# A change to a kernel

A Trainium2 kernel in raw Bass. Each change is traced through the code before it is run; then its result is given, and at the end why.

## The inputs

From the reference program:

~~~python
kernel_name = 'mk_flamingo_gated_d2_seqx_r4_70f2af'
~~~

The reference program's inputs, by name, type and shape:

~~~text
x: float32 [4, 512, 256]
ctx_1024: float32 [4, 64, 256]
mask_1x1xSxS2_ik0: int32 [1, 1, 512, 64]
g_xattn: float32 [2]
g_ffn: float32 [2]
L0_xattn_Wq: float32 [256, 256]
L0_xattn_Wk: float32 [256, 256]
L0_xattn_Wv: float32 [256, 256]
L0_xattn_Wo: float32 [256, 256]
L0_ffn_Wr: float32 [256, 8]
L0_ffn_br: float32 [8]
L0_ffn_W1: float32 [8, 256, 1024]
L0_ffn_b1: float32 [8, 1024]
L0_ffn_W2: float32 [8, 1024, 512]
L0_ffn_b2: float32 [8, 512]
L0_ffn_W3: float32 [8, 512, 256]
L0_ffn_b3: float32 [8, 256]
L1_xattn_Wq_w: float32 [256, 256]
L1_xattn_Wq_b: float32 [256]
L1_xattn_Wk_w: float32 [256, 256]
L1_xattn_Wk_b: float32 [256]
L1_xattn_Wv_w: float32 [256, 256]
L1_xattn_Wv_b: float32 [256]
L1_xattn_Wo_w: float32 [256, 256]
L1_xattn_Wo_b: float32 [256]
L1_ffn_gate_w: float32 [2, 256]
L1_ffn_w1: float32 [2, 256, 1024]
L1_ffn_b1: float32 [2, 1024]
L1_ffn_w2: float32 [2, 1024, 256]
L1_ffn_b2: float32 [2, 256]
L1_ffn_sw1: float32 [256, 1024]
L1_ffn_sb1: float32 [1024]
L1_ffn_sw2: float32 [1024, 256]
L1_ffn_sb2: float32 [256]
~~~

## The kernel

This version passes the check below. Parts that the changes do not touch are left out, as marked.

~~~python
import numpy as np
from contextlib import ExitStack
import concourse.bass as bass
from concourse import mybir
F32 = mybir.dt.float32
F32R = mybir.dt.float32r
BF16 = mybir.dt.bfloat16
I32 = mybir.dt.int32
ALU = mybir.AluOpType
ACT = mybir.ActivationFunctionType
AX = mybir.AxisListType
B, S, D = 4, 512, 256
# ... lines 13 to 16 left out
T = B * S
NT = T // P
TB = S // P
# ... lines 20 to 25 left out
SLOT = 256
# ... lines 27 to 37 left out
def mm3(nc, out, wh, wl, xh, xl, start, stop):
    nc.tensor.matmul(out, wh, xh, start=start, stop=False)
    nc.tensor.matmul(out, wh, xl, start=False, stop=False)
    return nc.tensor.matmul(out, wl, xh, start=False, stop=stop)
def layernorm_stats(nc, link, x_tiles, st, mv, var, half, tmp, rstd, shift):
    n = len(x_tiles)
    for i, x in enumerate(x_tiles):
        last = nc.vector.bn_stats(st[:, i, :], x)
    link(last)
    for i in range(n):
        last = nc.vector.bn_aggr(mv[:, i, :], st[:, i, :])
    link(last)
    link(nc.vector.tensor_scalar(var, mv[:, :, 1], EPS, None, ALU.add))
    nc.vector.tensor_scalar(half, mv[:, :, 1], EPS, -0.5, ALU.add, ALU.mult)
    link(nc.vector.tensor_scalar(rstd.bitcast(I32), var.bitcast(I32), 1, None, ALU.logical_shift_right))
    link(nc.vector.tensor_scalar(rstd.bitcast(I32), rstd.bitcast(I32), -1.0, float(RSQRT_SEED), ALU.mult, ALU.add))
    for _ in range(3):
        link(nc.vector.tensor_tensor(tmp, rstd, rstd, ALU.mult))
        link(nc.vector.tensor_tensor(tmp, tmp, half, ALU.mult))
        link(nc.vector.scalar_tensor_tensor(out=rstd, in0=tmp, scalar=1.5, in1=rstd, op0=ALU.add, op1=ALU.mult))
    return nc.vector.scalar_tensor_tensor(out=shift, in0=mv[:, :, 0], scalar=-1.0, in1=rstd, op0=ALU.mult, op1=ALU.mult)
def attention_phase(nc, k, L, io):
    soft = L == 1
    E = E1 if soft else E0
    ctx = ExitStack()
    with ctx:
        def sb(name, shape, dt=F32):
            return ctx.enter_context(nc.sbuf_tensor(f"{name}_{L}", shape, dt))
        def sem(name):
            return ctx.enter_context(nc.semaphore(f"{name}_{L}"))
# ... lines 68 to 79 left out
        qT_hi = sb("qT_hi", [P, 2, C, S], F32R)
        qT_lo = sb("qT_lo", [P, 2, C, S], F32R)
        oT_hi = sb("oT_hi", [P, C, S], F32R)
        oT_lo = sb("oT_lo", [P, C, S], F32R)
        rw = sb("rw", [P, C, E])
        xrT = sb("xrT", [P, C, S]) if not soft else None
        ctx_hi, ctx_lo = (sb(n, [P, C, B, 2, KEYS], F32R) for n in ("ctx_hi", "ctx_lo"))
        if soft:
# ... lines 88 to 91 left out
            bo_hi = sb("bo_hi", [P, D], F32R)
            bo_lo = sb("bo_lo", [P, D], F32R)
            ones_r = sb("ones_r", [P, P], F32R)
# ... lines 95 to 100 left out
            pT = sb("pT", [P, PAIRS, S])
            ctx_raw = sb("ctx_raw", [P, C, B, KEYS])
            den, rden = sb("den", [P, 2, HEADS]), sb("rden", [P, 2, HEADS])
            yg = w_raw[:, 0:2].rearrange("p w c d -> p (w c) d")
        else:
            ctx_raw = sb("ctx_raw", [P, C, B, KEYS])
            br = sb("br", [P, E])
            prob = sb("prob", [P, 3, S])
# ... lines 109 to 113 left out
        n1_ok, t1_done, th1_ok, tl1_ok = (sem(n) for n in ("n1_ok", "t1_done", "th1_ok", "tl1_ok"))
        n2_ok, t2_done, th2_ok, st1_ok, st2_ok = (sem(n) for n in ("n2_ok", "t2_done", "th2_ok", "st1_ok", "st2_ok"))
        q_done, qh_ok, ql_ok = sem("q_done"), sem("qh_ok"), sem("ql_ok")
        s_done, p_ok, pv_done, ol_ok = (sem(n) for n in ("s_done", "p_ok", "pv_done", "ol_ok"))
        y_done, y_used, lg_done, lg_ok = (sem(n) for n in ("y_done", "y_used", "lg_done", "lg_ok"))
        if soft:
            cl_ok, mx_ok, sub_ok, sum_ok, nm_ok, pt_done, pc_ok, oh_ok, rw_ok, tl2_ok, yg_ok = (
                sem(n) for n in ("cl_ok", "mx_ok", "sub_ok", "sum_ok", "nm_ok", "pt_done", "pc_ok", "oh_ok", "rw_ok", "tl2_ok", "yg_ok"))
        else:
            x_ld = [sem(f"x_ld{b}") for b in range(B - 1)]
            x_ld.append(x_ld[-1])
            i_ok, mk_ok, tg_ok, g_ld, z_ok, z_st = (sem(n) for n in ("i_ok", "mk_ok", "tg_ok", "g_ld", "z_ok", "z_st"))
# ... lines 126 to 132 stand in the diff
            if not soft:
                sp.dma_start(k["x"][:, 0:TB, :], io["x"][0]).then_inc(x_ld[0], 16)
                sp.dma_start(ctx_raw[:], io["ctx"]).then_inc(ctx_ld, 16)
                sp.dma_start(w_raw[:], io["wa"][L]).then_inc(w_ld, 16)
                for b in range(1, B):
# ... lines 138 to 140 left out
                sp.dma_start(rw[:], io["rw"][L]).then_inc(c_ld, 16)
# ... lines 142 to 152 left out
            else:
                sp.dma_start(ctx_raw[:], io["ctx"]).then_inc(ctx_ld, 16)
                sp.dma_start(w_raw[:], io["wa"][L]).then_inc(w_ld, 16)
# ... lines 156 to 159 left out
                sp.dma_start(rw[:], io["rw"][L]).then_inc(c_ld, 16)
        @block.gpsimd
        def _(pool):
            if soft:
                def gather(b):
                    if b:
                        pool.wait_ge(st1_ok, b)
                    for i in range(TB):
                        t = b * TB + i
                        pool.indirect_dma_start(out=yg[:, i, :], out_offset=None, in_=k["ys0"],
                                                in_offset=bass.IndirectOffsetOnAxis(ap=k["pos0"][:, t:t + 1], axis=0)).then_inc(yg_ok, 16)
# ... lines 171 to 185 stand in the diff
                                                rden[:, (n - 1) % 2, :, None].to_broadcast([P, HEADS, KEYS]), ALU.mult).then_inc(nm_ok, 1)
            else:
                nc.gpsimd.memset(k["ident"][:], 0.0).then_inc(i_ok, 1)
                nc.gpsimd.memset(k["head_rows"][:], 1.0).then_inc(i_ok, 1)
                nc.gpsimd.memset(k["below"][:], 1.0).then_inc(i_ok, 1)
# ... lines 191 to 204 left out
        def _(act):
            act.wait_ge(ctx_ld, 16)
            nc.scalar.activation(ctx_hi[:], ctx_raw[:, :, :, None, :].to_broadcast([P, C, B, 2, KEYS]), ACT.Copy).then_inc(ctxh_ok, 1)
            act.wait_ge(w_ld, 16)
            for w in range(4):
                nc.scalar.activation(w_hi[:, w], w_raw[:, w], ACT.Copy).then_inc(wh_ok, 1)
            if not soft:
# ... lines 212 to 217 left out
            if soft:
# ... lines 219 to 221 left out
            else:
                last = nc.scalar.activation(kT[:], ps[:, 4:6, 0:B * KEYS], ACT.Copy)
            last.then_inc(kT_ok, 1)
            act.wait_ge(kT_ok, 1)
            if not soft:
                act.wait_ge(mk_ok, 3)
            def spread(c):
                for h in range(HPC):
                    nc.scalar.activation(kz_hi[:, :, c, h * KEYS:(h + 1) * KEYS],
                                         kT[:, c, :].rearrange("p (b n) -> p b n", b=B), ACT.Copy,
                                         scale=k["head_rows"][:, h:h + 1]).then_inc(kzh_ok, 1)
            def input_hi(b):
                act.wait_ge(t1_done, b + 1)
                nc.scalar.activation(k["xT_hi"][:, :, b * S:(b + 1) * S], ps[:, 0:2, :], ACT.Copy).then_inc(th1_ok, 1)
            def q_hi(b):
                act.wait_ge(q_done, b + 1)
                if b >= 2:
                    act.wait_ge(s_done, (TB if soft else PAIRS) * (b - 1))
                if soft:
                    for m in range(C):
                        last = nc.scalar.activation(qT_hi[:, b % 2, m], ps[:, 2 + m, :], ACT.Identity, bias=bq[:, m:m + 1])
                else:
                    last = nc.scalar.activation(qT_hi[:, b % 2], ps[:, 2:4, :], ACT.Copy)
                last.then_inc(qh_ok, 1)
            def norm_1(b):
                act.wait_ge(st1_ok, b + 1)
                if b:
                    act.wait_ge(t1_done, b)
                for i in range(TB):
                    last = nc.scalar.activation(xq[:, i, :], k["x"][:, b * TB + i, :], ACT.Identity,
                                                bias=ln_shift[:, 0, i:i + 1], scale=ln_rstd[:, 0, i:i + 1])
                last.then_inc(n1_ok, 1)
            def norm_2(b):
                act.wait_ge(st2_ok, b + 1)
                for i in range(TB):
                    last = nc.scalar.activation(k["xn"][:, b * TB + i, :], k["x"][:, b * TB + i, :], ACT.Identity,
                                                bias=ln_shift[:, 1, i:i + 1], scale=ln_rstd[:, 1, i:i + 1])
                last.then_inc(n2_ok, 1)
            spread(0)
            if soft:
                norm_1(0)
            input_hi(0)
# ... lines 264 to 269 stand in the diff
                def attend(b, pairs):
                    for j in pairs:
                        n = b * PAIRS + j
                        act.wait_ge(s_done, n + 1)
                        if n >= 3:
                            act.wait_ge(pv_done, n - 2)
                        nc.scalar.activation(prob[:, n % 3, :], ps[:, 4 + n % 2, :], ACT.Sigmoid, scale=SCALE).then_inc(p_ok, 1)
                for s in range(B + 1):
                    if s + 1 < B:
                        input_hi(s + 1)
                    if s < B:
                        attend(s, range(0, PAIRS // 2))
                    if s >= 1:
                        norm_2(s - 1)
                    if s + 1 < B:
                        q_hi(s + 1)
                    if s < B:
                        attend(s, range(PAIRS // 2, PAIRS))
                    if s + 2 < B:
                        norm_1(s + 2)
                    if s >= 1:
                        act.wait_ge(t2_done, s)
                        if s > 1:
                            act.wait_ge(lg_done, s - 1)
                        nc.scalar.activation(xrT[:], ps[:, 0:2, :], ACT.Copy).then_inc(th2_ok, 1)
            else:
                for n in range(TICKS):
                    b, r = divmod(n, TB)
                    if 1 <= n < NT + 1:
                        act.wait_ge(sub_ok, n)
                        nc.scalar.activation(sc[:, (n - 1) % 3], sc[:, (n - 1) % 3], ACT.Exp, scale=SCALE).then_inc(p_ok, 1)
                    if 2 <= n < NT + 2:
                        act.wait_ge(pt_done, n - 1)
                        if (n - 2) % TB == 0 and n > 2:
                            act.wait_ge(pv_done, (n - 2) // TB)
# ... lines 305 to 326 stand in the diff
            def link(ins):
                chain[0] += 1
                ins.then_inc(dve_chain, 1)
                dve.wait_ge(dve_chain, chain[0])
            def statistics(b, kind, done, used):
                if b:
                    dve.wait_ge(used, b)
                layernorm_stats(nc, link, [k["x"][:, t, :] for t in range(b * TB, (b + 1) * TB)], ln_st, ln_mv, ln_var[:],
                                ln_half[:], ln_tmp[:], ln_rstd[:, kind], ln_shift[:, kind]).then_inc(done, 1)
                dve.wait_ge(done, b + 1)
# ... lines 337 to 347 stand in the diff
            def norm_2(b):
                statistics(b, 1, st2_ok, n2_ok)
            def input_lo(b, th, tl):
                dve.wait_ge(th, b + 1)
                nc.vector.tensor_tensor(k["xT_lo"][:, :, b * S:(b + 1) * S], ps[:, 0:2, :],
                                        f32(k["xT_hi"][:, :, b * S:(b + 1) * S]), ALU.subtract).then_inc(tl, 1)
            def q_lo(b):
                dve.wait_ge(qh_ok, b + 1)
                if soft:
                    for m in range(C):
                        last = nc.vector.scalar_tensor_tensor(out=qT_lo[:, b % 2, m], in0=ps[:, 2 + m, :], scalar=bq[:, m:m + 1],
                                                              in1=f32(qT_hi[:, b % 2, m]), op0=ALU.add, op1=ALU.subtract)
                else:
                    last = nc.vector.tensor_tensor(qT_lo[:, b % 2], ps[:, 2:4, :], f32(qT_hi[:, b % 2]), ALU.subtract)
                last.then_inc(ql_ok, 1)
            def output_parts(b, c):
                if b and c == 0:
                    dve.wait_ge(y_done, TB * b)
# ... lines 366 to 371 stand in the diff
                for i in range(TB):
                    n = b * TB + i
                    dve.wait_ge(y_done, n + 1)
                    nc.vector.scalar_tensor_tensor(out=k["x"][:, n, :], in0=ps[:, 2 + n % 2, 0:D], scalar=k["tg"][:, L:L + 1],
                                                   in1=k["x"][:, n, :], op0=ALU.mult, op1=ALU.add).then_inc(y_used, 1)
# ... lines 377 to 383 stand in the diff
                    last = nc.vector.tensor_tensor(k["lg0"][:, b * TB:(b + 1) * TB, :], lg, br[:, None, :].to_broadcast([P, TB, E]), ALU.add)
                last.then_inc(lg_ok, 1)
            def weights_lo(w):
                dve.wait_ge(wh_ok, w + 1)
                nc.vector.tensor_tensor(w_lo[:, w], w_raw[:, w], f32(w_hi[:, w]), ALU.subtract).then_inc(wl_ok, 1)
            def spread_lo(c):
                for h in range(HPC):
                    dve.wait_ge(kzh_ok, c * HPC + h + 1)
                    nc.vector.scalar_tensor_tensor(out=kz_lo[:, :, c, h * KEYS:(h + 1) * KEYS],
                                                   in0=kT[:, c, :].rearrange("p (b n) -> p b n", b=B), scalar=k["head_rows"][:, h:h + 1],
                                                   in1=f32(kz_hi[:, :, c, h * KEYS:(h + 1) * KEYS]),
                                                   op0=ALU.mult, op1=ALU.subtract).then_inc(kzl_ok, 1)
# ... lines 396 to 401 left out
            if not soft:
                norm_1(0)
            weights_lo(WQ)
            weights_lo(WO)
            if soft:
                norm_1(0)
            dve.wait_ge(c_ld, CLD)
            if soft:
                link(nc.vector.tensor_copy(rw_hi[:], rw[:]))
                link(nc.vector.tensor_copy(bo_hi[:], bo[:]))
                link(nc.vector.memset(cap[:, 0, :], 1.0))
                nc.vector.tensor_tensor(rw_lo[:], rw[:], f32(rw_hi[:]), ALU.subtract).then_inc(rw_ok, 1)
                nc.vector.tensor_tensor(bo_lo[:], bo[:], f32(bo_hi[:]), ALU.subtract).then_inc(rw_ok, 1)
                nc.vector.tensor_copy(ones_r[:].rearrange("p (a n) -> p a n", a=2), cap[:, 0:1, :].to_broadcast([P, 2, KEYS])).then_inc(rw_ok, 1)
                dve.wait_ge(rw_ok, 3)
                link(nc.vector.tensor_scalar(cap[:], mask_i[:], 0.0, HUGE - MASKED, ALU.not_equal, ALU.mult))
                link(nc.vector.tensor_scalar(cap[:], cap[:], MASKED, None, ALU.add))
            dve.wait_ge(vz0, 2 if soft else 1)
            for b in range(B):
                dve.wait_ge(vp_done, b + 1)
                src = ps[:, 6 + b % 2, 0:D].rearrange("p (j a d) -> p j a d", a=2, d=HD)
                for a in range(2):
                    r = slice(a * KEYS, (a + 1) * KEYS)
                    if soft:
                        last = nc.vector.tensor_tensor(vz[r, b, :, a * HD:(a + 1) * HD], src[r, :, a, :],
                                                       bv[r, :].rearrange("p (j a d) -> p j a d", a=2, d=HD)[:, :, a, :], ALU.add)
                    else:
                        last = nc.vector.tensor_copy(vz[r, b, :, a * HD:(a + 1) * HD], src[r, :, a, :])
                last.then_inc(vz_ok, 1)
            spread_lo(0)
            input_lo(0, th1_ok, tl1_ok)
# ... lines 433 to 438 stand in the diff
                        input_lo(s + 1, th1_ok, tl1_ok)
                    if s >= 1:
                        norm_2(s - 1)
                    if s < B:
                        output_parts(s, 0)
                    if s + 1 < B:
                        q_lo(s + 1)
                    if s + 2 < B:
                        norm_1(s + 2)
                    if s < B:
                        output_parts(s, 1)
                        residual(s)
                    if s >= 1:
                        logits(s - 1)
            else:
                for n in range(TICKS):
                    b, r = divmod(n, TB)
                    if n < NT:
# ... lines 457 to 465 left out
                        nc.vector.tensor_reduce(top[:, n % 2], sc[:, n % 3], AX.X, ALU.max).then_inc(mx_ok, 1)
                    if 1 <= n < NT + 1:
                        dve.wait_ge(p_ok, n)
                        if n >= 3:
# ... lines 470 to 493 stand in the diff
                pe.wait_ge(n1_ok, b + 1)
                if b:
                    pe.wait_ge(tl1_ok, b)
                if not soft and b >= 3:
                    pe.wait_ge(th2_ok, b - 2)
                for c in range(C):
                    for i in range(TB):
                        last = nc.tensor.transpose(ps[:, c, i * P:(i + 1) * P], xq[:, i, c * P:(c + 1) * P], k["ident"][:])
                last.then_inc(t1_done, 1)
            def q_proj(b):
                pe.wait_ge(tl1_ok, b + 1)
                pe.wait_ge(wl_ok, WQ + 1)
                if b:
                    pe.wait_ge(ql_ok, b)
                if not soft:
                    if b >= 2:
                        pe.wait_ge(y_used, TB * (b - 1))
# ... lines 511 to 517 stand in the diff
                        last = mm3(nc, ps[:, 2 + m, :], w_hi[:, WQ, c, w], w_lo[:, WQ, c, w],
                                   k["xT_hi"][:, c, b * S:(b + 1) * S], k["xT_lo"][:, c, b * S:(b + 1) * S], c == 0, c == C - 1)
                last.then_inc(q_done, 1)
            def project(b):
                pe.wait_ge(ol_ok, (1 if soft else C) * (b + 1))
# ... lines 523 to 538 stand in the diff
                    for i in range(TB):
                        last = nc.tensor.transpose(ps[:, c, i * P:(i + 1) * P], k["xn"][:, b * TB + i, c * P:(c + 1) * P], k["ident"][:])
                last.then_inc(t2_done, 1)
            def logits(b):
                pe.wait_ge(tl2_ok if soft else th2_ok, b + 1)
# ... lines 544 to 550 stand in the diff
                            last = nc.tensor.matmul(o, xrT[:, c, i * P:(i + 1) * P], rw[:, c, :], start=c == 0, stop=c == C - 1)
                last.then_inc(lg_done, 1)
            def attend(b, pairs):
                for j in pairs:
                    n = b * PAIRS + j
                    if j < PAIRS:
# ... lines 557 to 559 left out
                        mm3(nc, ps[:, 4 + n % 2, :], kz_hi[:, b, c, o:o + P], kz_lo[:, b, c, o:o + P],
                            qT_hi[:, b % 2, c], qT_lo[:, b % 2, c], True, True).then_inc(s_done, 1)
                    if j:
                        jj = j - 1
                        pe.wait_ge(p_ok, n)
                        if jj % 4 == 0 and b:
                            pe.wait_ge(ol_ok, C * (b - 1) + jj // 4 + 1)
                        r = 2 * HD * (jj % 4)
                        nc.tensor.matmul(ps[r:r + 2 * HD, 6 + jj // 4, :], vz[:, b, jj, :], prob[:, (n - 1) % 3, :],
                                         start=True, stop=True).then_inc(pv_done, 1)
            def scores(n):
                b, i = divmod(n, TB)
                if i == 0:
                    pe.wait_ge(ql_ok, b + 1)
                if n:
                    pe.wait_ge(cl_ok, n)
                t = slice(i * P, (i + 1) * P)
                for c in range(C):
                    last = mm3(nc, ps[:, 6 + c, :], qT_hi[:, b % 2, c, t], qT_lo[:, b % 2, c, t],
                               kz_hi[:, b, c, :], kz_lo[:, b, c, :], True, True)
                last.then_inc(s_done, 1)
# ... lines 581 to 583 left out
                    pe.wait_ge(pc_ok, n)
                for j in range(PAIRS):
                    last = nc.tensor.transpose(ps[:, 4 + j // 4, (j % 4) * P:(j % 4 + 1) * P],
                                               sc[:, n % 3, 2 * j:2 * j + 2, :].rearrange("p h n -> p (h n)"), k["ident"][:])
                last.then_inc(pt_done, 1)
# ... lines 589 to 597 stand in the diff
                last.then_inc(pv_done, 1)
            pe.wait_ge(wl_ok, WK + 1)
            pe.wait_ge(ctxl_ok, 1)
            for m in range(C):
                for c in range(C):
                    w = slice(m * P, (m + 1) * P)
                    last = mm3(nc, ps[:, 4 + m, 0:B * KEYS], w_hi[:, WK, c, w], w_lo[:, WK, c, w],
# ... lines 605 to 607 left out
            for b in range(B):
                if b >= 2:
                    pe.wait_ge(vz_ok, b - 1)
                if b == 2:
                    if not soft:
                        pe.wait_ge(i_ok, 5)
                        pe.wait_ge(mk_ok, 3)
                    input_T(0)
                for c in range(C):
                    last = mm3(nc, ps[:, 6 + b % 2, 0:D], ctx_hi[:, c, b].rearrange("p t n -> p (t n)"),
# ... lines 618 to 620 left out
            if soft:
# ... lines 622 to 626 left out
            if not soft:
                for s in range(B + 1):
                    if s + 1 < B:
                        input_T(s + 1)
                    if s == 0:
                        pe.wait_ge(ql_ok, 1)
                    if s < B:
                        pe.wait_ge(ql_ok, s + 1)
# ... lines 635 to 639 left out
                    if s >= 1:
                        pe.wait_ge(tl1_ok, min(s + 2, B))
                        if s >= 2:
                            pe.wait_ge(th2_ok, s - 1)
                        rows_T(s - 1)
                    if s < B:
                        pe.wait_ge(ql_ok, min(s + 2, B))
                        if s >= 2:
                            pe.wait_ge(lg_ok, s - 1)
                        project(s)
                    if s >= 1:
                        pe.wait_ge(y_used, TB * min(s + 1, B))
                        if s >= 2:
# ... lines 653 to 681 stand in the diff
        self.meta_ok, self.pos_ok = meta_ok, pos_ok
def routing_steps(nc, k, L, sb, sem):
    E = E1 if L else E0
    lg, pos, meta, xs = (k[f"{n}{L}"] for n in ("lg", "pos", "meta", "xs"))
    top = sb("top", [P, NT])
    eq = sb("eq", [P, NT, E])
    rank = sb("rank", [P, E])
    oh = sb("oh", [P, NT, E])
    oh_b = sb("oh_b", [P, NT, E], BF16)
    tot = sb("tot", [P, E, NT])
    inside = sb("inside", [P, E, NT])
    upto = sb("upto", [P, E, NT])
# ... lines 694 to 701 left out
    place = sb("place", [P, NT, E])
    posf = sb("posf", [P, NT])
    chain_s, consts, oh_ok, pre_ok, pos_ok, scat, meta_ok = (
        sem(n) for n in ("r_chain", "consts", "oh_ok", "pre_ok", "pos_ok", "scat", "meta_ok"))
    if L:
        exp_step = sem("exp_step")
    ps = k["ps"]
    def on_pool(pool):
# ... lines 710 to 721 left out
        for t in range(NT):
            pool.indirect_dma_start(out=xs, out_offset=bass.IndirectOffsetOnAxis(ap=pos[:, t:t + 1], axis=0),
                                    in_=k["xn"][:, t, :], in_offset=None).then_inc(scat, 16)
        pool.wait_ge(scat, 16 * NT)
    def on_act(act):
        if L:
            act.wait_ge(exp_step, 1)
            nc.scalar.activation(eq[:], eq[:], ACT.Exp).then_inc(exp_step, 1)
    def on_dve(dve, between=lambda step: None):
        chain = [0]
        def link(ins):
            chain[0] += 1
            ins.then_inc(chain_s, 1)
            dve.wait_ge(chain_s, chain[0])
        def first_best(src):
            link(nc.vector.tensor_reduce(top[:], src, AX.X, ALU.max))
            link(nc.vector.tensor_tensor(eq[:], src, top[:, :, None].to_broadcast([P, NT, E]), ALU.is_ge))
            link(nc.vector.tensor_tensor(eq[:], eq[:], rank[:, None, :].to_broadcast([P, NT, E]), ALU.mult))
            link(nc.vector.tensor_reduce(top[:], eq[:], AX.X, ALU.max))
            link(nc.vector.tensor_tensor(oh[:], eq[:], top[:, :, None].to_broadcast([P, NT, E]), ALU.is_ge))
        dve.wait_ge(consts, E + T // SLOT + 6)
        if L:
            link(nc.vector.tensor_reduce(top[:], lg[:], AX.X, ALU.max))
            nc.vector.tensor_tensor(eq[:], lg[:], top[:, :, None].to_broadcast([P, NT, E]), ALU.subtract).then_inc(exp_step, 1)
            dve.wait_ge(exp_step, 2)
            link(nc.vector.tensor_copy(lg[:], eq[:]))
        first_best(lg[:])
        nc.vector.tensor_copy(oh_b[:], oh[:]).then_inc(oh_ok, 1)
        between(0)
        dve.wait_ge(pre_ok, 1)
        link(nc.vector.tensor_copy(tot[:], ps[:, 1, 0:NT * E].rearrange("p (t e) -> p e t", e=E)))
        link(nc.vector.tensor_tensor_scan(upto[:].rearrange("p e t -> p (e t)"), inside[:].rearrange("p e t -> p (e t)"),
                                          tot[:].rearrange("p e t -> p (e t)"), 0.0, ALU.mult, ALU.add))
        link(nc.vector.tensor_tensor(over[:], upto[:, :, NT - 1:NT].to_broadcast([P, E, T // SLOT]),
                                     step[:, None, :].to_broadcast([P, E, T // SLOT]), ALU.is_gt))
        link(nc.vector.tensor_reduce(slots[:], over[:], AX.X, ALU.add))
        link(nc.vector.tensor_scalar(some[:], slots[:], 0.0, None, ALU.is_gt))
        link(nc.vector.tensor_tensor_scan(ends[:, 1:E + 1], ones[:], slots[:], 0.0, ALU.mult, ALU.add))
        link(nc.vector.tensor_tensor_scan(seen[:, 1:E + 1], ones[:], some[:], 0.0, ALU.mult, ALU.add))
        link(nc.vector.scalar_tensor_tensor(out=word[:], in0=ends[:, 1:E + 1], scalar=float(1 << BITS), in1=ends[:, 0:E],
                                            op0=ALU.mult, op1=ALU.add))
        link(nc.vector.scalar_tensor_tensor(out=word[:], in0=seen[:, 0:E], scalar=float(1 << 2 * BITS), in1=word[:],
                                            op0=ALU.mult, op1=ALU.add))
# ... lines 765 to 768 left out
        link(nc.vector.tensor_scalar(slots[:], ends[:, 0:E], float(SLOT), float(0 if L else SLOT), ALU.mult, ALU.add))
        link(nc.vector.tensor_tensor(tot[:], tot[:], slots[:, :, None].to_broadcast([P, E, NT]), ALU.add))
        link(nc.vector.tensor_tensor(place[:], ps[:, 0, 0:NT * E].rearrange("p (t e) -> p t e", e=E),
                                     tot[:].rearrange("p e t -> p t e"), ALU.add))
        link(nc.vector.tensor_tensor(place[:], place[:], oh[:], ALU.mult))
        link(nc.vector.tensor_reduce(posf[:], place[:], AX.X, ALU.add))
        nc.vector.tensor_copy(pos[:], posf[:]).then_inc(pos_ok, 1)
    def on_pe(pe):
        pe.wait_ge(oh_ok, 1)
        rows = oh_b[:].rearrange("p t e -> p (t e)")
        nc.tensor.matmul(ps[:, 0, 0:NT * E], k["below"][:], rows, start=True, stop=True)
        nc.tensor.matmul(ps[:, 1, 0:NT * E], k["ones_b"][:], rows, start=True, stop=True).then_inc(pre_ok, 1)
# ... lines 781 to 788 left out
def experts_phase(nc, k, io):
    BL = M1 + M2
    ctx = ExitStack()
    with ctx:
# ... lines 793 to 817 left out
        gelu_ok, hh_ok, hl_ok, y_done, y_used = (sem(n) for n in ("gelu_ok", "hh_ok", "hl_ok", "y_done", "y_used"))
        ps, meta, xs, ys = k["ps"], k["meta0"], k["xs0"], k["ys0"]
# ... lines 820 to 838 left out
        def _(pool):
            def rows_of(scratch, s):
                return scratch[bass.ds((s + 1) * SLOT, SLOT), :].rearrange("(t p) d -> p t d", p=P)
            def slot(s, e=None):
                pool.wait_ge(gt_done, s + 1)
                pool.dma_start(xg[:], rows_of(xs, s + 1)).then_inc(xg_ld, 16)
                pool.wait_ge(y_used, HALVES * s + HALVES)
# ... lines 846 to 865 left out
            pool.wait_ge(y_used, HALVES * n1 + HALVES)
# ... lines 867 to 869 left out
        def _(act):
            def slot(s, v=None):
                for m in range(BL):
# ... lines 873 to 875 left out
                    if v is not None and m in W2_AT:
# ... lines 877 to 879 left out
                        nc.scalar.activation(w2_hi[:, i], w2_raw[:, i], ACT.Copy).then_inc(w2h_ok, 1)
                    if v is not None and m == W3_AT:
                        act.wait_ge(w3_ld, 16 * v + 16)
                        act.wait_ge(y_done, (s + 1) * HALVES + 1)
                        nc.scalar.activation(w3_hi[:], w3_raw[:], ACT.Copy).then_inc(w3h_ok, 1)
                    if m == M1 - 1:
                        transposed(s + 1)
            def transposed(s):
                act.wait_ge(gt_done, s + 1)
                nc.scalar.activation(gT_hi[:], ps[:, 0, :].rearrange("p (c n) -> p c n", c=C), ACT.Copy).then_inc(gh_ok, 1)
# ... lines 890 to 892 left out
            with act.Fori(0, E0) as e:
                n0, n1, v = slots_of(nc, act, meta, e, SLOTS0)
                with act.If(n0 < n1):
# ... lines 896 to 898 left out
                    for h in range(W1Q):
                        w = slice(h * Q1, (h + 1) * Q1)
                        nc.scalar.activation(w1_hi[:, w], w1_raw[:, w], ACT.Copy).then_inc(w1h_ok, 1)
# ... lines 902 to 912 left out
        def _(dve):
# ... lines 914 to 917 left out
            def finish(s, loads):
                dve.wait_ge(b3_ld, 16 * loads)
                dve.wait_ge(y_st, 16 * s + 16)
                for t in range(HALVES):
                    dve.wait_ge(y_done, HALVES * s + t + 2)
                    nc.vector.tensor_tensor(yo[:, t], ps[:, 4 + t, 0:D], b3e[:], ALU.add).then_inc(y_used, 1)
# ... lines 924 to 966 left out
        def _(pe):
# ... lines 968 to 974 left out
            def slot(s, v=None):
                pe.wait_ge(gl_ok, s + 1)
                for m in range(M1):
# ... lines 978 to 980 left out
                    for c in range(C):
                        last = mm3(nc, ps[:, 2 + m % 2, 0:SLOT], w1_hi[:, m, c], w1_lo[:, m, c], gT_hi[:, c], gT_lo[:, c], c == 0, c == C - 1)
                    last.then_inc(hb_done, 1)
                transpose_slot(s + 1)
                for m in range(M2):
# ... lines 986 to 988 left out
                    for j in range(M1):
                        if m == 0:
                            pe.wait_ge(hl_ok, s * BL + j + 3)
                        last = mm3(nc, ps[:, 2 + m % 2, 0:SLOT], w2_hi[:, m, j], w2_lo[:, m, j], h_hi[:, j], h_lo[:, j], j == 0, j == M1 - 1)
# ... lines 993 to 995 left out
                pe.wait_ge(y_used, HALVES * s + 2)
                for j in range(M2):
                    pe.wait_ge(hl_ok, s * BL + M1 + j + 3)
                    for t in range(HALVES):
                        r = slice(t * P, (t + 1) * P)
                        last = mm3(nc, ps[:, 4 + t, 0:D], h_hi[:, M1 + j, r], h_lo[:, M1 + j, r], w3_hi[:, j], w3_lo[:, j], j == 0, j == M2 - 1)
                        if j == M2 - 1:
                            last.then_inc(y_done, 1)
            pe.sem_inc(hb_done, 1)
            pe.sem_inc(y_done, HALVES + 1)
# ... lines 1006 to 1018 left out
def last_ffn_phase(nc, k, io, out):
# ... lines 1020 to 1023 left out
    with ctx:
# ... lines 1025 to 1032 left out
        yg = k["xn"]
# ... lines 1034 to 1051 left out
        relu_ok, hh_ok, hl_ok, y_done, y_used = (sem(n) for n in ("relu_ok", "hh_ok", "hl_ok", "y_done", "y_used"))
        ps, meta, xs, ys = k["ps"], k["meta1"], k["xs1"], k["ys1"]
# ... lines 1054 to 1077 left out
        def _(pool):
            def slot(s):
                pool.wait_ge(gt_done, s + 1)
                pool.dma_start(xg, xs[bass.ds((s + 1) * SLOT, SLOT), :].rearrange("(t p) d -> p t d", p=P)).then_inc(xg_ld, 16)
                pool.wait_ge(y_used, HALVES * (s + PB) + HALVES + 2)
# ... lines 1083 to 1085 left out
            pool.dma_start(ys[SLOTS1 * SLOT:(SLOTS1 + 1) * SLOT, :].rearrange("(t p) d -> p t d", p=P), yg[:, 0:HALVES, :]).then_inc(y_st, 16)
# ... lines 1087 to 1096 left out
            nc.gpsimd.tensor_tensor(tick[:, 1:2], tick[:, 0:1], tick[:, 0:1], ALU.add).then_inc(tick_ok, 1)
            pool.wait_ge(tick_ok, 2)
            for t in range(NT):
                pool.indirect_dma_start(out=yg[:, t, :], out_offset=None, in_=ys,
                                        in_offset=bass.IndirectOffsetOnAxis(ap=k["pos1"][:, t:t + 1], axis=0)).then_inc(got, 16)
        @block.scalar
        def _(act):
            def weights_hi(n):
                act.wait_ge(w_ld[n % 2], 16 * (n // 2 + 1))
                nc.scalar.activation(parts(n)[0], raw[n % 2], ACT.Copy).then_inc(wh_ok, 1)
# ... lines 1107 to 1113 left out
            def transposed(s):
                act.wait_ge(gt_done, s + 1)
                nc.scalar.activation(gT_hi[:], ps[:, 0, :].rearrange("p (c n) -> p c n", c=C), ACT.Copy).then_inc(gh_ok, 1)
# ... lines 1117 to 1136 left out
        def _(dve):
            chain = [0]
            def link(ins):
                chain[0] += 1
                ins.then_inc(chain_s, 1)
                dve.wait_ge(chain_s, chain[0])
# ... lines 1143 to 1158 left out
            def add_shared(q, t, x_tile):
                dve.wait_ge(y_done, HALVES * q + t + 1)
                nc.vector.scalar_tensor_tensor(out=x_tile, in0=ps[:, 4 + t, 0:D], scalar=k["tg"][:, 3:4], in1=x_tile,
                                               op0=ALU.mult, op1=ALU.add).then_inc(y_used, 1)
            def add_routed(t):
                return nc.vector.scalar_tensor_tensor(out=k["x"][:, t, :], in0=yg[:, t, :], scalar=k["tg"][:, 3:4],
                                                      in1=k["x"][:, t, :], op0=ALU.mult, op1=ALU.add)
            dve.sem_inc(hl_ok, 2)
            dve.sem_inc(y_used, 2)
# ... lines 1168 to 1184 left out
            link(nc.vector.tensor_tensor(row[:, 0], b2[:, 0], b2[:, 1], ALU.add))
            link(nc.vector.tensor_tensor(row[:, 0], row[:, 0], b2[:, E1], ALU.add))
            link(nc.vector.tensor_copy(row[:, 1], row[:, 0]))
            dve.wait_ge(row_done, E1)
            for e in range(E1):
                link(nc.vector.tensor_tensor(row[:, e], row[:, e], ps[:, 7 - e, 0:D], ALU.add))
            for e in range(E1):
                n0, n1, _ = slots_of(nc, dve, meta, e, SLOTS1)
                with dve.If(n0 < n1):
                    with dve.Fori(n0, n1) as s:
# ... lines 1195 to 1197 left out
                        for t in range(HALVES):
                            dve.wait_ge(y_done, HALVES * (s + PB) + t + 1)
                            nc.vector.tensor_tensor(yo[:, t], ps[:, 4 + t, 0:D], row[:, e], ALU.add).then_inc(y_used, 1)
# ... lines 1201 to 1207 left out
            dve.wait_ge(y_used, (UNITS - PB + n1) * HALVES + 2)
            dve.wait_ge(got, 16 * NT)
# ... lines 1210 to 1216 left out
            dve.wait_ge(y_used, (UNITS + n1) * HALVES + 2)
            dve.sem_inc(x_ok, TB)
        @block.tensor
        def _(pe):
# ... lines 1221 to 1227 left out
            def unit(q, f, xh, xl, between=lambda: None, weights=None):
                if weights:
                    pe.wait_ge(wl_ok, weights[0])
                for m in range(MH):
                    pe.wait_ge(relu_ok, q * MH + m + 1)
                    w = slice(m * P, (m + 1) * P)
                    for c in range(C):
                        last = mm3(nc, ps[:, 2 + m % 2, 0:SLOT], w1_hi[:, f, c, w], w1_lo[:, f, c, w], xh(c), xl(c), c == 0, c == C - 1)
# ... lines 1236 to 1239 left out
                for t in range(HALVES):
                    pe.wait_ge(y_used, HALVES * q + t + 1)
                    r = slice(t * P, (t + 1) * P)
                    for j in range(MH):
                        if t == 0:
                            pe.wait_ge(hl_ok, q * MH + j + 3)
                        last = mm3(nc, ps[:, 4 + t, 0:D], h_hi[:, j, r], h_lo[:, j, r], w2_hi[:, f, j], w2_lo[:, f, j], j == 0, j == MH - 1)
                    last.then_inc(y_done, 1)
            def shared(q, u, weights=None):
                unit(q, E1, lambda c: k["xT_hi"][:, c, bass.ds(u * SLOT, SLOT)],
# ... lines 1250 to 1255 left out
            for e in range(E1):
                pe.wait_ge(wl_ok, EARLY + 2 * (e + 1))
                pe.wait_ge(rb_ok, e + 1)
                for j in range(MH):
                    last = mm3(nc, ps[:, 6 + e, 0:D], rb_hi[:, j], rb_lo[:, j], w2_hi[:, e, j], w2_lo[:, e, j], j == 0, j == MH - 1)
# ... lines 1261 to 1272 left out
def build(nc, io, out):
    ctx = ExitStack()
    with ctx:
        def sb(name, shape, dt=F32):
            return ctx.enter_context(nc.sbuf_tensor(name, shape, dt))
        k = {
            "ps": ctx.enter_context(nc.psum_tensor("psum", [P, 8, 512], F32)),
            "x": sb("x_res", [P, NT, D]),
            "xn": sb("x_norm", [P, NT, D]),
# ... lines 1282 to 1285 left out
            "g_raw": sb("g_raw", [P, 4]), "tg": sb("tg", [P, 4]),
            "lg0": sb("lg0", [P, NT, E0]), "lg1": sb("lg1", [P, NT, E1]),
            "pos0": sb("pos0", [P, NT], I32), "pos1": sb("pos1", [P, NT], I32),
            "meta0": sb("meta0", [1, E0 + 1], I32), "meta1": sb("meta1", [1, E1 + 1], I32),
        }
        for L, most in ((0, SLOTS0), (1, SLOTS1)):
            for n in ("xs", "ys"):
                k[f"{n}{L}"] = nc.dram_tensor(f"{n}{L}", ((most + 2 - L) * SLOT, D), F32, kind="Internal").ap()
        for L in range(2):
            with ExitStack() as inner:
                def isb(name, shape, dt=F32):
                    return inner.enter_context(nc.sbuf_tensor(f"{name}_{L}", shape, dt))
                if not L:
                    k["zeros"] = isb("zeros", [P, 1024 // P * D])
                k["xT_hi"], k["xT_lo"] = isb("xT_hi", [P, C, T], F32R), isb("xT_lo", [P, C, T], F32R)
                attention_phase(nc, k, L, io)
                if L:
                    last_ffn_phase(nc, k, io, out)
            if not L:
                experts_phase(nc, k, io)
def kernel(**inputs):
# ... lines 1307 to 1351 left out
    return r.results[0]["out_0"].reshape(B, S, D)
~~~

## The check

Each version is built for the chip and then run in the instruction-level simulator with its race detector on. The run must end, and the outputs must be finite and agree with the reference within bounds. A version can fail by a data race, a semaphore race, a deadlock, NaN or inf, wrong values, a read of memory that it has not written, or a refusal by the build. The simulator fills memory that was never written with NaN and refuses most reads of bytes that still belong to an earlier tile. The race detector takes semaphore waits and drains, with what follows from them, as order. Queue order serves between TensorE's matmuls and transposes, except in the row-tile case below; on another engine it does not order a compute instruction's write after an earlier compute instruction's read, whatever the distance. It also counts as data races, when nothing orders them, two engines on one PSUM bank and 32-partition quadrant, reads included; two matmuls from different row tiles of one tiling mode into one bank and quadrant; and two Pool instructions in which different Q7 cores both read or both write the same 16 partitions, the cores being counted from each operand's start partition. A wait on an engine's compute instruction covers its earlier compute instructions. Most reads of SBUF or PSUM bytes last written under another tensor's name are refused, padding included.

## Change 1, to the kernel above

~~~diff
--- before.py
+++ after.py
@@ -126,7 +126,7 @@
         WK, WV, WQ, WO = range(4)
         ps = k["ps"]
         CLD = 16 * (6 if soft else 2)
-        TICKS = NT + TB + 3
+        TICKS = NT + 2 * TB + 2
         block = ctx.enter_context(nc.Block())
         @block.sync
         def _(sp):
@@ -171,15 +171,15 @@
                 nc.gpsimd.memset(bo[:], 0.0).then_inc(vz0, 1)
                 nc.gpsimd.memset(vz[:], 0.0).then_inc(vz0, 1)
                 pool.wait_ge(wl_ok, WV + 1)
-                gather(0)
-                gather(1)
+                for b in range(3):
+                    gather(b)
                 for n in range(NT + 1):
                     if n < NT:
                         pool.wait_ge(mx_ok, n + 1)
                         nc.gpsimd.tensor_tensor(sc[:, n % 3], sc[:, n % 3], top[:, n % 2, :, None].to_broadcast([P, HEADS, KEYS]),
                                                 ALU.subtract).then_inc(sub_ok, 1)
-                        if n % TB == 1 and n // TB + 2 < B:
-                            gather(n // TB + 2)
+                        if n % TB == 1 and n // TB + 3 < B:
+                            gather(n // TB + 3)
                     if n:
                         pool.wait_ge(sum_ok, n)
                         nc.gpsimd.tensor_tensor(sc[:, (n - 1) % 3], sc[:, (n - 1) % 3],
@@ -264,6 +264,8 @@
             spread(1)
             norm_1(1)
             q_hi(0)
+            if soft:
+                input_hi(1)
             if not soft:
                 act.wait_ge(g_ld, 16)
                 nc.scalar.activation(k["tg"][:], k["g_raw"][:], ACT.Tanh).then_inc(tg_ok, 1)
@@ -305,22 +307,24 @@
                         i = (n - 2) % TB
                         nc.scalar.activation(pT[:, :, i * P:(i + 1) * P], ps[:, 4:6, :].rearrange("p a (j q) -> p (a j) q", q=P),
                                              ACT.Copy).then_inc(pc_ok, 1)
-                    if r == 0 and b + 1 < B:
-                        input_hi(b + 1)
-                    if r == 1 and b + 1 < B:
-                        q_hi(b + 1)
-                    if r == 1 and 0 <= b - 2 < B:
-                        act.wait_ge(t2_done, b - 1)
-                        nc.scalar.activation(k["xT_hi"][:, :, (b - 2) * S:(b - 1) * S], ps[:, 0:2, :], ACT.Copy).then_inc(th2_ok, 1)
-                    if r == 1 and b + 2 < B:
-                        norm_1(b + 2)
-                    if r == 2 and 0 <= b - 1 < B:
-                        act.wait_ge(pv_done, b)
-                        if b >= 2:
-                            act.wait_ge(y_done, TB * (b - 1))
-                        nc.scalar.activation(oT_hi[:], ps[:, 2:4, :], ACT.Copy).then_inc(oh_ok, 1)
-                    if r == 3 and 0 <= b - 1 < B:
-                        norm_2(b - 1)
+                    if r == 0 and 0 <= b - 3 < B:
+                        act.wait_ge(t2_done, b - 2)
+                        nc.scalar.activation(k["xT_hi"][:, :, (b - 3) * S:(b - 2) * S], ps[:, 0:2, :], ACT.Copy).then_inc(th2_ok, 1)
+                    if r == 1:
+                        if b + 1 < B:
+                            q_hi(b + 1)
+                        if b + 2 < B:
+                            norm_1(b + 2)
+                    if r == 2 and 0 <= b - 2 < B:
+                        norm_2(b - 2)
+                    if r == 3:
+                        if b + 2 < B:
+                            input_hi(b + 2)
+                        if 0 <= b - 1 < B:
+                            act.wait_ge(pv_done, b)
+                            if b >= 2:
+                                act.wait_ge(y_done, b - 1)
+                            nc.scalar.activation(oT_hi[:], ps[:, 2:4, :], ACT.Copy).then_inc(oh_ok, 1)
         @block.vector
         def _(dve):
             chain = [0]
@@ -337,11 +341,8 @@
             def norm_1(b):
                 if soft:
                     dve.wait_ge(yg_ok, 16 * TB * (b + 1))
-                    for i in range(TB):
-                        t = b * TB + i
-                        last = nc.vector.scalar_tensor_tensor(out=k["x"][:, t, :], in0=yg[:, i, :], scalar=k["tg"][:, 2:3],
-                                                              in1=k["x"][:, t, :], op0=ALU.mult, op1=ALU.add)
-                    link(last)
+                    xb = k["x"][:, b * TB:(b + 1) * TB, :]
+                    link(nc.vector.scalar_tensor_tensor(out=xb, in0=yg, scalar=k["tg"][:, 2:3], in1=xb, op0=ALU.mult, op1=ALU.add))
                 else:
                     dve.wait_ge(x_ld[b], 16 if b < B - 2 else 32)
                 statistics(b, 0, st1_ok, n1_ok)
@@ -366,6 +367,12 @@
                 dve.wait_ge(pv_done, b * PAIRS + (c + 1) * PAIRS // C)
                 link(nc.vector.tensor_copy(oT_hi[:, c], ps[:, 6 + c, :]))
                 nc.vector.tensor_tensor(oT_lo[:, c], ps[:, 6 + c, :], f32(oT_hi[:, c]), ALU.subtract).then_inc(ol_ok, 1)
+            def residual_batch(b):
+                dve.wait_ge(y_done, b + 1)
+                xb = k["x"][:, b * TB:(b + 1) * TB, :]
+                nc.vector.scalar_tensor_tensor(out=xb, in0=ps[:, 0:2, :].rearrange("p a (t d) -> p (a t) d", d=D), scalar=k["tg"][:, L:L + 1],
+                                               in1=xb, op0=ALU.mult, op1=ALU.add).then_inc(y_used, 1)
+                dve.wait_ge(y_used, b + 1)
             def residual(b):
                 if b == 0 and not soft:
                     dve.wait_ge(tg_ok, 1)
@@ -377,7 +384,7 @@
                 dve.wait_ge(y_used, (b + 1) * TB)
             def logits(b):
                 dve.wait_ge(lg_done, b + 1)
-                lg = ps[:, 2, 0:TB * E].rearrange("p (i e) -> p i e", e=E)
+                lg = ps[:, 0 if soft else 2, 0:TB * E].rearrange("p (i e) -> p i e", e=E)
                 if soft:
                     last = nc.vector.tensor_copy(k["lg1"][:, b * TB:(b + 1) * TB, :], lg)
                 else:
@@ -433,6 +440,8 @@
             spread_lo(1)
             norm_1(1)
             q_lo(0)
+            if soft:
+                input_lo(1, th1_ok, tl1_ok)
             if not soft:
                 for s in range(B + 1):
                     if s + 1 < B:
@@ -470,24 +479,25 @@
                             dve.wait_ge(nm_ok, n - 2)
                         link(nc.vector.tensor_reduce(den[:, n % 2], sc[:, (n - 1) % 3], AX.X, ALU.add))
                         nc.vector.reciprocal(rden[:, (n - 1) % 2], den[:, n % 2]).then_inc(sum_ok, 1)
-                    if r == 0 and b + 1 < B:
-                        input_lo(b + 1, th1_ok, tl1_ok)
+                    if r == 0:
+                        if 0 <= b - 3 < B:
+                            input_lo(b - 3, th2_ok, tl2_ok)
+                        if b + 2 < B:
+                            norm_1(b + 2)
                     if r == 1:
                         if b + 1 < B:
                             q_lo(b + 1)
                         if 0 <= b - 2 < B:
-                            input_lo(b - 2, th2_ok, tl2_ok)
+                            residual_batch(b - 2)
+                            norm_2(b - 2)
+                    if r == 2 and 0 <= b - 3 < B:
+                        logits(b - 3)
+                    if r == 3:
                         if b + 2 < B:
-                            norm_1(b + 2)
-                    if r == 2:
-                        if 0 <= b - 2 < B:
-                            logits(b - 2)
+                            input_lo(b + 2, th1_ok, tl1_ok)
                         if 0 <= b - 1 < B:
                             dve.wait_ge(oh_ok, b)
                             nc.vector.tensor_tensor(oT_lo[:], ps[:, 2:4, :], f32(oT_hi[:]), ALU.subtract).then_inc(ol_ok, 1)
-                    if r == 3 and 0 <= b - 1 < B:
-                        residual(b - 1)
-                        norm_2(b - 1)
         @block.tensor
         def _(pe):
             def input_T(b):
@@ -511,7 +521,7 @@
                     if b >= 3:
                         pe.wait_ge(lg_ok, b - 2)
                 elif b >= 3:
-                    pe.wait_ge(y_used, TB * (b - 2))
+                    pe.wait_ge(ol_ok, b - 2)
                 for m in range(C):
                     for c in range(C):
                         w = slice(m * P, (m + 1) * P)
@@ -523,16 +533,21 @@
                 pe.wait_ge(wl_ok, 4)
                 for i in range(TB):
                     n = b * TB + i
-                    if n >= 2:
-                        pe.wait_ge(y_used, n - 1)
+                    if soft:
+                        o = ps[:, i // 2, (i % 2) * D:(i % 2 + 1) * D]
+                    else:
+                        o = ps[:, 2 + n % 2, 0:D]
+                        if n >= 2:
+                            pe.wait_ge(y_used, n - 1)
                     for c in range(C):
                         t = slice(i * P, (i + 1) * P)
-                        last = mm3(nc, ps[:, 2 + n % 2, 0:D], oT_hi[:, c, t], oT_lo[:, c, t],
+                        last = mm3(nc, o, oT_hi[:, c, t], oT_lo[:, c, t],
                                    w_hi[:, WO, c, :], w_lo[:, WO, c, :], c == 0, c == C - 1 and not soft)
                     if soft:
-                        nc.tensor.matmul(ps[:, 2 + n % 2, 0:D], ones_r[:], bo_hi[:], start=False, stop=False)
-                        last = nc.tensor.matmul(ps[:, 2 + n % 2, 0:D], ones_r[:], bo_lo[:], start=False, stop=True)
-                    last.then_inc(y_done, 1)
+                        nc.tensor.matmul(o, ones_r[:], bo_hi[:], start=False, stop=False)
+                        last = nc.tensor.matmul(o, ones_r[:], bo_lo[:], start=False, stop=True)
+                    if not soft or i == TB - 1:
+                        last.then_inc(y_done, 1)
             def rows_T(b):
                 pe.wait_ge(n2_ok, b + 1)
                 for c in range(C):
@@ -544,7 +559,7 @@
                 for i in range(TB):
                     t = slice(b * S + i * P, b * S + (i + 1) * P)
                     for c in range(C):
-                        o = ps[:, 2, i * E:(i + 1) * E]
+                        o = ps[:, 0 if soft else 2, i * E:(i + 1) * E]
                         if soft:
                             last = mm3(nc, o, k["xT_hi"][:, c, t], k["xT_lo"][:, c, t], rw_hi[:, c, :], rw_lo[:, c, :], c == 0, c == C - 1)
                         else:
@@ -589,9 +604,6 @@
             def weighted(b):
                 pe.wait_ge(pc_ok, TB * (b + 1))
                 pe.wait_ge(ql_ok, min(b + 3, B))
-                if b:
-                    pe.wait_ge(y_used, TB * b)
-                    pe.wait_ge(lg_ok, b)
                 for j in range(PAIRS):
                     r, c = 2 * HD * (j % 4), j // 4
                     last = nc.tensor.matmul(ps[r:r + 2 * HD, 2 + c, :], vz[:, b, j, :], pT[:, j, :], start=True, stop=True)
@@ -653,29 +665,39 @@
                             pe.wait_ge(lg_ok, s - 1)
                         logits(s - 1)
             else:
+                input_T(1)
+                scores(0)
                 for n in range(TICKS):
                     b, r = divmod(n, TB)
-                    if n < NT:
-                        scores(n)
+                    if r == 2 and 0 <= b - 1 < B:
+                        weighted(b - 1)
                     if 2 <= n < NT + 2:
                         probs_T(n - 2)
-                    if r == 0 and b + 1 < B:
-                        input_T(b + 1)
-                    if r == 1:
+                    if n + 1 < NT:
+                        scores(n + 1)
+                    if r == 0:
                         if b + 1 < B:
                             q_proj(b + 1)
                         if 0 <= b - 2 < B:
                             pe.wait_ge(tl1_ok, min(b + 2, B))
-                            rows_T(b - 2)
-                    if r == 2:
-                        if 0 <= b - 2 < B:
-                            pe.wait_ge(ql_ok, min(b + 2, B))
-                            pe.wait_ge(y_used, TB * (b - 1))
-                            logits(b - 2)
-                        if 0 <= b - 1 < B:
-                            weighted(b - 1)
-                    if r == 3 and 0 <= b - 1 < B:
-                        project(b - 1)
+                            if b >= 3:
+                                pe.wait_ge(tl2_ok, b - 2)
+                            project(b - 2)
+                    if r == 1 and 0 <= b - 3 < B:
+                        pe.wait_ge(y_used, min(b - 1, B))
+                        logits(b - 3)
+                    if r == 2 and b + 2 < B:
+                        if b >= 2:
+                            pe.wait_ge(y_used, b - 1)
+                        if b >= 3:
+                            pe.wait_ge(lg_ok, b - 2)
+                        input_T(b + 2)
+                    if r == 3 and 0 <= b - 2 < B:
+                        pe.wait_ge(tl1_ok, min(b + 3, B))
+                        pe.wait_ge(y_used, b - 1)
+                        if b >= 3:
+                            pe.wait_ge(lg_ok, b - 2)
+                        rows_T(b - 2)
 class Routing:
     def __init__(self, pool, act, dve, pe, meta_ok, pos_ok):
         self.pool, self.act, self.dve, self.pe = pool, act, dve, pe
~~~

### Trace

1. The diff, hunk by hunk.
 - `TICKS`: `NT + TB + 3` becomes `NT + 2 * TB + 2`.
 - Pool: gathers 0 to 2 come before the loop; later ones are `gather(n // TB + 3)`, into `yg`, with `yg_ok` and `st1_ok`.
 - ACT prologue: `input_hi(1)`. ACT loop: the second `xT_hi` copy is at r=0 for b-3, `norm_2(b-2)` at r=2, `input_hi(b+2)` and `oT_hi` at r=3; `y_done` now counts batches.
 - DVE `norm_1`: one instruction over four tiles. `residual_batch`: reads banks 0 and 1, one `y_used` per batch. `logits` reads bank 0 when soft. Prologue: `input_lo(1)`.
 - DVE loop: r=0 `input_lo(b-3)` and `norm_1(b+2)`; r=1 `q_lo`, residual, `norm_2`; r=2 `logits(b-3)`; r=3 `input_lo(b+2)` and `oT_lo`.
 - PE: `q_proj` waits on `ol_ok`; `project` writes banks 0 and 1; `logits` writes bank 0; `weighted` loses two waits; the tick loop is reordered, with `scores` one tick ahead.

2. Constants. T = 4*512 = 2048 and `NT = T // P` = 16 with 128 partitions; `TB = S // P` = 4. Old TICKS = 23, so n ran 0..22. New TICKS = 16 + 8 + 2 = 26, so n runs 0..25, and the last trip is b=6, r=1.

3. Pool start. `gather(2)` waits `st1_ok` >= 2, which DVE's prologue `norm_1(1)` gives. That needs `gather(1)` and ACT's `norm_1(0)`, and neither depends on the Pool tick loop. At n=1 `gather(3)` waits `st1_ok` 3, from DVE `norm_1(2)` at n=0. That one's statistics wait `n1_ok` 2, from ACT's prologue `norm_1(1)`, which needs only `t1_done` 1. No cycle arises here.

4. Can the early PE ticks stall? `input_T(1)` needs `n1_ok` 2 and `tl1_ok` 1, both from prologues. At n=0 `scores(1)` waits `cl_ok` 1, then `q_proj(1)` waits `tl1_ok` 2, which the new `input_lo(1)` supplies. The increment of `cl_ok` is in a line left out. At n=2 `input_T(2)` waits `n1_ok` 3, from ACT `norm_1(2)` at n=1, which needs `t1_done` 2 from before the loop. ACT `input_hi(2)` at n=3 follows `t1_done` 3. PE at n=4, `q_proj(2)`, waits `tl1_ok` 3 from DVE at n=3. These counts meet.

5. Banks 2 and 3 with the removed waits. `weighted` lost `y_used` and `lg_ok`; projection and logits have left these banks when soft. What guards `weighted(1)` at n=10 against the reads of `oT_hi` and `oT_lo`? PE's `project(0)` at n=8 waited `ol_ok` 1, and `oT_lo` waited `oh_ok`, so both reads are covered. `ql_ok` 4 covers `q_proj(3)`. For `q_proj(3)` itself, the line `pe.wait_ge(ol_ok, b - 2)` asks for 1, from DVE at n=7. The order holds for both.

6. Banks 0 and 1, middle trips.
 - n=8: `project(0)` waits `tl1_ok` 4, given by DVE `input_lo(3)` at n=7.
 - n=9: `residual_batch(0)` follows `y_done` 1 and gives `y_used` 1.
 - n=11: `rows_T(0)` waits `y_used` 1 and `n2_ok` 1 (ACT at n=10).
 - n=12: ACT copies on `t2_done` 1, DVE gives `tl2_ok` 1, and `project(1)` waits for it.
 - n=13: `logits(0)` waits `y_used` 2, given by DVE's residual in that tick; that residual waits only `y_done` 2 from n=12.
 - n=14: DVE reads logits 0.
 - n=15: `rows_T(1)` waits `lg_ok` 1.
No unordered access shows in this rotation. Each half-bank group in `project` completes before the next `start`, so the bank-wide clearing that the Trainium skill's PSUM page describes (bits only, not data) loses no sum.

7. Operands. `residual_batch` takes one PSUM input and one SBUF input, with a [P,1] scalar. The PSUM view covers 2 × 512 = 1024 columns, matching 4 × 256. `norm_1` reads `yg` as four rows of 256 in the same layout as `xb`. The VectorE rule of at most one PSUM tensor input is kept.

8. WAR on `oT_hi`: at n=11 ACT waits `y_done` 1 (b=2, `b - 1`), which is `project(0)`'s single increment on its last matmul. For b=4 it waits 3, from `project(2)` at n=16. The scale of the semaphore agrees on ACT, DVE and PE.

9. Last trips. Does each deferred stage reach batch 3?
 - `project(3)`: b=5, r=0, n=20.
 - Residual 3 and DVE `norm_2(3)`: n=21. ACT `norm_2(3)`: n=22.
 - `rows_T(3)`: b=5, r=3, n=23, after `lg_ok` 3 (DVE at n=22).
 - ACT and DVE second transpose parts for batch 3: b=6, r=0, n=24.
 - PE `logits(3)`: b=6, r=1, n=25, the last trip; `y_used` min(5,4) = 4 is met.
 - DVE `if r == 2 and 0 <= b - 3 < B: logits(b - 3)`: batch 3 needs b=6, r=2, so n=26. `range(26)` stops at 25.
DVE `logits(3)` is therefore never emitted.

10. Is there a drain after the loop? In the diff the DVE loop's r=3 branch is followed directly by `@block.tensor`, so no trailing call exists. In the old code `logits(b - 2)` for batch 3 fell at b=5, r=2, n=22, the last trip of 23. The new count is one short.

11. Consequence. `k["lg1"][:, b * TB:(b + 1) * TB, :]` for b=3, tiles 12..15, is the only printed write of that quarter. `lg1` is allocated once in `build` under its own name. No printed wait in the attention phase asks for `lg_ok` 4, so no stall intervenes: the largest wait is `lg_ok` 3 in `rows_T(3)`.

12. Next reader. `routing_steps` for L=1 runs `nc.vector.tensor_reduce(top[:], lg[:], AX.X, ALU.max)` over all 16 tiles, followed by the subtraction and Exp. The first of these reads tiles 12..15, which were never written; NaN in the routing would only follow from that read.

13. Weighing. The rotation of banks and semaphores traces clean in the printed lines. The missing last DVE tick is certain on every schedule and is met at the first routing read of `lg1`. The forecast is a read of memory never written; NaN is the symptom that would follow it, and is the second choice.

Verdict before the run: it reads memory that it has not written, or goes out of bounds (chance of passing: 4 in 100).

### Result

The version read memory that it had not written, or went out of bounds.

~~~text
RuntimeError: Attempt to read data for sbuf tensor lg1 (id: 15) accessed memory that's partially uninitialized
~~~

## Trying a fix

Steps 9 to 12 found this fault. The tensor `lg1` in the message is partially uninitialized because `TICKS` is 26 and DVE `logits(3)` needs n=26. The number 15 is only the tensor's id. The repair must supply a 27th trip, shared by the five loops' schedule.

~~~diff
--- before.py
+++ after.py
@@ -127,5 +127,5 @@
         ps = k["ps"]
         CLD = 16 * (6 if soft else 2)
-        TICKS = NT + 2 * TB + 2
+        TICKS = NT + 2 * TB + 3
         block = ctx.enter_context(nc.Block())
         @block.sync
~~~

With `TICKS` 27, n=26 gives b=6, r=2, so DVE runs `logits(3)` on `lg_done` 4, which PE supplies at n=25, and tiles 12 to 15 of `lg1` are written. The printed PE and ACT guards emit nothing at n=26. No space changes. The remaining risk is a race or mismatch in the new bank rotation that the early stop hid, or a left-out line; the printed waits on banks 0 to 3 trace clean. Chance of passing: 90 in 100.

The patched version passed the check.

The run confirms that one added trip clears the read of `lg1`; the patched version was not run on a chip. The patch cures the fault and gives up no part of the change. The cause's "the five loops' schedule" is wrong: three printed loops, on ACT, DVE and PE, use `range(TICKS)`, and Pool's is `range(NT + 1)`. No hunk was tested alone.

## Why change 1 failed

The deciding rule, no read of unwritten memory, is the check's. Before the change, `logits(b - 2)` reached batch 3 on the last of 23 trips, which protected these tiles. The likely reader is the first `tensor_reduce` in `routing_steps`; the message does not name the instruction. By the code a chip would be harmed too (not run): a quarter of the routing logits would be whatever bytes SBUF held.

The trace in hindsight. The forecast was right. Steps 9 and 10 decided it, and step 10's "one short" equals the repair.

Two statements in the trace are false, and neither changes the forecast. Step 11 calls the write in `logits` the only printed write of that quarter; `link(nc.vector.tensor_copy(lg[:], eq[:]))` in `routing_steps` writes all of `lg1` too when L is 1, but only after the first reads of it. Step 3 says that ACT's `norm_1(1)` "needs only `t1_done` 1"; it also waits `act.wait_ge(st1_ok, b + 1)`, that is `st1_ok` 2, which DVE's prologue gives, so there is still no cycle.

Step 4 rested on a left-out line for `cl_ok`. The patched version, which differs from the failing one only in `TICKS`, settles the doubts over the bank rotation and the removed waits in the simulator only.

To carry over. When a software-pipelined loop's stages are moved to later ticks, compute for each engine the tick at which the last batch reaches its last stage, and check that the trip count exceeds it.
